# A change to a kernel

A Trainium2 kernel in raw Bass for eight cores. Each change is traced through the code before it is run; then its result is given, and at the end why.

## The inputs

The reference program's inputs, by name, type and shape, before any split over the cores:

~~~text
L0_attn_x: float32 [4, 4096, 1024]
L0_attn_A_ssm: float32 [1024, 16]
L0_attn_B_ssm: float32 [1024, 16]
L0_attn_C_ssm: float32 [1024, 16]
L0_attn_D_ssm: float32 [1024]
L0_attn_scale1: float32 [1024]
L0_attn_scale2: float32 [1024]
L0_attn_w1: float32 [1024, 4096]
L0_attn_b1: float32 [4096]
L0_attn_w2: float32 [4096, 1024]
L0_attn_b2: float32 [1024]
L0_ffn_g_shared: float32 [1024]
L0_ffn_W1_s: float32 [2, 1024, 4096]
L0_ffn_b1_s: float32 [2, 4096]
L0_ffn_W2_s: float32 [2, 4096, 1024]
L0_ffn_b2_s: float32 [2, 1024]
L0_ffn_g_routed: float32 [1024]
L0_ffn_W1_r: float32 [8, 1024, 4096]
L0_ffn_b1_r: float32 [8, 4096]
L0_ffn_W2_r: float32 [8, 4096, 1024]
L0_ffn_b2_r: float32 [8, 1024]
L0_ffn_centroids: float32 [1024, 8]
~~~

## The kernel

This version passes the check below. Parts that the changes do not touch are left out, as marked.

~~~python
import contextlib
import numpy as np
import ml_dtypes
import concourse.bass as bass
import concourse.mybir as mybir
from concourse.bass_utils import run_bass_kernel_spmd
F32 = mybir.dt.float32
BF16 = mybir.dt.bfloat16
AF = mybir.ActivationFunctionType
ALU = mybir.AluOpType
AX = mybir.AxisListType
D = 1024
G = 8
NS = 16
HID = 4096
NH = HID // 128
NER, NES = 8, 2
EPS_LN = 1e-5
EPS_RMS = 1e-6
EPS_FFN = 1.1920929e-7
TT = 512
NCORES = 8
U32 = mybir.dt.uint32
SLOTS = (4, 4, 4, 4, 4, 4, 3, 3, 2, 2, 2, 2, 1, 1, 1)
NI = len(SLOTS)
T0 = [sum(SLOTS[:i]) for i in range(NI + 1)]
NPT = T0[NI]
BT = 512
NSLOT = 8
NCH = 16
BATCH, SEQ = 4, 4096
CL = 16
CB = 64
NG4 = 32
def build_program(NT=4):
    TC = NT * TT
    NC = TC // CL
    NTG = TC // 128
    nc = bass.Bass("TRN2", target_bir_lowering=False)
    dr = {}
    def din(name, shape, dt=F32):
        dr[name] = nc.dram_tensor(name, list(shape), dt, kind="ExternalInput")
    din("x", (TC, D))
    din("xp", (TC, D))
    din("W1a", (NCH * 128, 2048))
    din("W2a", (NCH * 128, 2048))
    din("W1s", (NES * NCH * 128, 2048))
    din("W2s", (NES * NCH * 128, 2048))
    din("W1r", (NER * NCH * 128, 2048))
    din("W2r", (NER * NCH * 128, 2048))
    din("A_c", (128, 2048))
    din("B_c", (128, 2048))
    din("C_c", (128, 2048))
    din("A_t", (128, 128))
    din("B_t", (128, 128))
    din("C_t", (128, 128))
    din("s1_c", (128, 128))
    din("D_c", (128, 128))
    din("DTC", (128, 20))
    din("SHIFT", (128, CL * 128))
    din("SAMEQ", (128, 128))
    din("SAMEJ", (128, 128))
    din("SAMEJB", (128, 128), BF16)
    din("s2_r", (128, G))
    din("gs_r", (128, G))
    din("gr_r", (128, G))
    din("b1a_r", (128, NH))
    din("b1s_r", (128, NES * NH))
    din("b1r_t", (NER * 128, NH))
    din("b2r", (NER, D))
    din("b2a0", (128, D))
    din("b2s0", (128, D))
    din("b2s1", (128, D))
    din("cent_r", (128, G * NER))
    din("IDENT", (128, 128))
    din("ONESBF", (128, 128), BF16)
    din("IDENTB", (128, 128), BF16)
    din("TRI", (128, 128), BF16)
    din("IOTAS", (128, 96))
    out_h = nc.dram_tensor("out", [TC, D], F32, kind="ExternalOutput")
    z_d = nc.dram_tensor("z_d", [TC, D], F32, kind="Internal")
    xs_d = nc.dram_tensor("xs_d", [NPT * 128, D], BF16, kind="Internal")
    y_d = nc.dram_tensor("y_d", [NPT * 128, D], F32, kind="Internal")
    es = contextlib.ExitStack()
    with es:
        def sbt(name, shape, dt=F32):
            return es.enter_context(nc.sbuf_tensor(name, list(shape), dt))
        def sem(name):
            return es.enter_context(nc.semaphore(name))
        XB = sbt("XB", (128, 2 * G * TC))
        BIG = XB[:, 0:G * TC]
        XR = XB[:, G * TC:2 * G * TC]
        MXS = sbt("MXS", (128, 8192))
        SCR = sbt("SCR", (128, 9536))
        COEF = sbt("COEF", (128, 320))
        BIA = sbt("BIA", (128, (1 + NES) * NH))
        B1T = sbt("B1T", (128, 2 * NH))
        B2ROW = sbt("B2ROW", (128, D))
        CENT = sbt("CENT", (128, G * NER))
        IOT = sbt("IOT", (128, 96))
        IDE = sbt("IDE", (128, 128))
        IDB = sbt("IDB", (128, 128), BF16)
        TRI = sbt("TRIB", (128, 128), BF16)
        ONE = sbt("ONE", (128, 128), BF16)
        CONSTV = sbt("CONSTV", (128, 16))
        ps = [es.enter_context(nc.psum_tensor(f"ps{i}", [128, TT], F32))
              for i in range(8)]
        ld_ssm = sem("ld_ssm")
        ld_const = sem("ld_const")
        ld_x = [sem(f"ld_x{i}") for i in range(4)]
        st_z = [sem(f"st_z{i}") for i in range(4)]
        ld_zx = sem("ld_zx")
        ld_b2a = sem("ld_b2a")
        ld_ring = [sem(f"ld_ring{i}") for i in range(NSLOT)]
        ld_b2s = sem("ld_b2s")
        zero_xs = sem("zero_xs")
        put_xs = sem("put_xs")
        ld_xs = sem("ld_xs")
        ld_b1 = [sem("ld_b1_0"), sem("ld_b1_1")]
        ld_b2 = sem("ld_b2")
        st_y = [sem(f"st_y{i}") for i in range(4)]
        ld_y = [sem("ld_y0"), sem("ld_y1")]
        st_out = sem("st_out")
        dve_done = sem("dve_done")
        AT = {}
        act_set = sem("act_set")
        act_tc = sem("act_tc")
        act_sq = sem("act_sq")
        act_st = sem("act_st")
        act_norm = sem("act_norm")
        act_tw = sem("act_tw")
        act_z = sem("act_z")
        act_inv = sem("act_inv")
        act_mb = sem("act_mb")
        act_x = sem("act_x")
        act_st4 = sem("act_st4")
        act_acc = sem("act_acc")
        act_sig = sem("act_sig")
        act_u = sem("act_u")
        act_r = sem("act_r")
        pe_tc = sem("pe_tc")
        pe_sum = sem("pe_sum")
        pe_sq = sem("pe_sq")
        pe_v = sem("pe_v")
        pe_y = sem("pe_y")
        pe_zs = sem("pe_zs")
        pe_mt = sem("pe_mt")
        pe_xt = sem("pe_xt")
        pe_lg = sem("pe_lg")
        pe_cs = sem("pe_cs")
        pe_ut = sem("pe_ut")
        pe_rk = sem("pe_rk")
        pe_u1 = sem("pe_u1")
        pe_u2 = sem("pe_u2")
        pe_tr = sem("pe_tr")
        pe_r1 = sem("pe_r1")
        pe_r2 = sem("pe_r2")
        block = es.enter_context(nc.Block())
        CONSTS = (0.0, 1.0, -0.5, -1.0, EPS_LN, EPS_RMS, EPS_FFN)
        for i, val in enumerate(CONSTS):
            nc.const_aps.register(F32, float(val), CONSTV[:, i:i + 1])
        Vc = MXS[:, 0:2048]
        Tc = MXS[:, 2048:4096]
        Wc = MXS[:, 4096:6144]
        Ac = SCR[:, 0:2048]
        Bc = SCR[:, 2048:4096]
        Cc = SCR[:, 4096:6144]
        (S1C, DC, At, Bt, Ct, T1, T2) = [
            SCR[:, 6144 + 128 * i:6272 + 128 * i] for i in range(7)]
        SHIFT = MXS[:, 6144:8192]
        SAMEQ = SCR[:, 7288:7416]
        SAMEJ = SCR[:, 7416:7544]
        SAMEJB = SCR[:, 7544:7608].bitcast(BF16)
        DTN = SCR[:, 7608:7624]
        DTP = SCR[:, 7624:7625]
        J15 = SCR[:, 7625:7626]
        IS15 = SCR[:, 7626:7627]
        dA16 = SCR[:, 7640:7768]
        KV = SCR[:, 7768:7896]
        (MU, VAR_, VE_, RS_, QV_, NT2) = [
            SCR[:, 7896 + 256 * i:8152 + 256 * i] for i in range(6)]
        AAc = B2ROW[:, 0:256]
        ABc = B2ROW[:, 256:512]
        RR = B2ROW[:, 512:640]
        INV = B2ROW[:, 640:768]
        MS = B2ROW[:, 768:896]
        XBc = XB[:, :].rearrange("p (c g) -> p c g", g=128)
        XRc = XR.rearrange("p (c g) -> p c g", g=128)
        mbf = BIG[:, 0:8192].bitcast(BF16)
        ZER = SCR[:, 8192:9216]
        def sqx(i):
            o = 6144 + (i % 2) * 1024
            return MXS[:, o:o + 1024].bitcast(BF16).rearrange(
                "p (c g) -> p c g", g=32)
        def Te(g):
            o = (g % 16) * 128
            return SCR[:, o:o + 128]
        def We(g):
            o = 6144 + (g % 16) * 128
            return MXS[:, o:o + 128]
        def Ve(g):
            o = 4096 + (g % 8) * 128
            return SCR[:, o:o + 128]
        def Sb(g):
            o = 2048 + (g % 8) * 256
            return SCR[:, o:o + 256]
        def sqz(k):
            o = 5120 + (k % 2) * 256
            return SCR[:, o:o + 256].bitcast(BF16)
        def z4(k):
            return XRc[:, :, 4 * k:4 * k + 4]
        def chunks(h, q, c0, c1):
            o = h * G * TC + c0 * 128
            return XB[q * 16:(q + 1) * 16, o:o + (c1 - c0) * 128].rearrange(
                "p (c g) -> p c g", g=128)
        def rows(t, q, c0, c1):
            return t[c0 * CL:c1 * CL, q * 128:(q + 1) * 128].rearrange(
                "(c j) g -> j c g", j=CL)
        xn_bf = MXS[:, :].bitcast(BF16)
        xn_v = xn_bf.rearrange("p (dg t) -> p dg t", t=TC)
        def cv8(i):
            return COEF[:, 280 + i * G:280 + (i + 1) * G]
        MVB = 8192 + 1208
        R8 = [SCR[:, 8192 + 128 * i:8192 + 128 * (i + 1)] for i in range(7)]
        LG, SG, M1, M2, EX, TQ, CU = R8
        MB = SCR[:, 9088:9152].bitcast(BF16)
        MV = SCR[:, 9152:9184]
        ST6 = SCR[:, 9184:9208]
        C16 = [SCR[:, 9208 + 16 * i:9208 + 16 * (i + 1)] for i in range(16)]
        (VE, RS, NT_, QV, I4, AA, AB, S1, SB, G1, G2, DN, PF, P1F, P2F,
         SM) = C16
        P1U = P1F.bitcast(U32)
        P2U = P2F.bitcast(U32)
        CS8 = SCR[:, 9464:9472]
        NB8 = SCR[:, 9472:9480]
        CB8 = SCR[:, 9480:9488]
        BS8 = SCR[:, 9488:9496]
        EID = SCR[:, 9496:9511]
        IDX = COEF[:, 0:NI * NCH].bitcast(U32)
        BIX = COEF[:, 240:255].bitcast(U32)
        EIX = COEF[:, 255:270].bitcast(U32)
        IO8 = IOT[:, 0:8]
        CI = IOT[:, 23:39]
        SIZE = IOT[:, 40:55]
        BASE = IOT[:, 55:70]
        TIE = IOT[:, 70:78]
        K128 = IOT[:, 78:94]
        def g3(ap, e=8):
            return ap.rearrange("p (g e) -> p g e", e=e)
        def over_e(col, e=8):
            return col.unsqueeze(2).broadcast_to(
                [col.shape[0], col.shape[1], e])
        def over_g(row, g):
            return row.unsqueeze(1).broadcast_to(
                [row.shape[0], g, row.shape[1]])
        OH = XR[:, 14336:14456]
        SW = XR[:, 14456:14576]
        SC_ = XR[:, 14576:14696]
        RST = XR[:, 14696:14816]
        LO15 = XR[:, 14816:14831]
        PA = XR[:, 14848:15088]
        PB = XR[:, 15088:15328]
        PC = XR[:, 15328:15568]
        uh_all = XR[:, 0:8192].bitcast(BF16)
        uh_all = XR[:, 0:8192].bitcast(BF16)
        hR = XR[:, 0:8192].bitcast(BF16)
        hF = XR[:, 0:4096].bitcast(BF16)
        hS = XR[:, 8192:12288].bitcast(BF16)
        xs_sb = XR[:, 12288:14336].bitcast(BF16)
        B2T = XR[:, 12288:13312]
        XT = [XR[:, 8192:9216], XR[:, 9216:10240]]
        ZX = XR[:, 4096:12288]
        xgT = [XR[:, 14336:16384].bitcast(BF16),
               XR[:, 10240:12288].bitcast(BF16)]
        ygat = [[XR[:, (2 * a + b) * 1024:(2 * a + b + 1) * 1024]
                 for b in range(2)] for a in range(2)]
        MEAN = MV.rearrange("p (g c) -> p g c", c=2)[:, :, 0]
        VAR = MV.rearrange("p (g c) -> p g c", c=2)[:, :, 1]
        def uh(tg):
            return uh_all[:, tg * 1024:(tg + 1) * 1024]
        def acc(tg, dmh=None):
            if dmh is None:
                return BIG[:, tg * 1024:(tg + 1) * 1024]
            return BIG[:, tg * 1024 + dmh * 512:tg * 1024 + (dmh + 1) * 512]
        def ystage(s_):
            return XR[:, 8192 + s_ * 512:8192 + (s_ + 1) * 512]
        def ring(j):
            o = (j % NSLOT) * 1024
            return SCR[:, o:o + 1024].bitcast(BF16)
        def ps_bf(i):
            return ps[i][:, :].bitcast(BF16)
        NF = 8
        NU = NF + NES * 8
        NSSM = 13
        NCONST = 11
        DC_N = 40
        @block.vector
        def _(vector):
            n = [0]
            def done(ins, *key):
                ins.then_inc(dve_done, 1)
                n[0] += 1
                if key:
                    AT[key] = n[0]
            def own():
                vector.wait_ge(dve_done, n[0])
            def tt_(out, a, c, op, *key):
                own()
                done(vector.tensor_tensor(out, a, c, op), *key)
            def ts_(out, a, s1, s2, op0, op1, *key):
                own()
                done(vector.tensor_scalar(out, a, s1, s2, op0, op1), *key)
            def stt_(out, a, s, c, op0, op1, *key):
                own()
                done(vector.scalar_tensor_tensor(out, a, s, c, op0, op1),
                     *key)
# ... lines 317 to 347 left out
            for sb in range(4):
# ... lines 349 to 358 left out
                done(vector.reduce_sum(
                    va, ps[b0 + 1][:, :].rearrange("p (c g) -> p c g", g=8),
                    AX.X), "sums", sb)
                ts_(mu, mu, 1.0 / D, None, ALU.mult, ALU.bypass)
                tt_(nt, mu, mu, ALU.mult)
                stt_(va, va, 1.0 / D, nt, ALU.mult, ALU.subtract)
                ts_(ve, va, EPS_LN, None, ALU.add, ALU.bypass, "ve0", sb)
                own()
                done(vector.reciprocal(qv, ve))
# ... lines 368 to 384 left out
            def expand_v(k):
                if k >= 2:
                    vector.wait_ge(pe_v, k - 1)
                o = 4096 + (k % 2) * 512
                done(vector.tensor_tensor(
                    SCR[:, o:o + 512].rearrange("p (g q n) -> p g q n",
                                                q=G, n=NS),
                    gn3(Vc)[:, 4 * k:4 * k + 4, :].unsqueeze(2)
                    .broadcast_to([128, 4, G, NS]),
                    SAMEQ.rearrange("p (q n) -> p q n", n=NS).unsqueeze(1)
                    .broadcast_to([128, 4, G, NS]), ALU.mult), "ve", k)
            def add_y(k):
                vector.wait_ge(pe_y, k + 1)
                done(vector.tensor_tensor(
                    z4(k), z4(k), over_e(RR, 4), ALU.mult))
                own()
                done(vector.tensor_tensor(
                    z4(k), z4(k),
                    ps[4 + k % 3][:, :].rearrange("p (g c) -> p c g", g=4),
                    ALU.add), "z", k)
# ... lines 405 to 428 left out
            for blk in range(17):
                if blk < 16:
                    for c in range(8 * blk, 8 * blk + 2):
                        done(vector.tensor_scalar(
                            mbf[:, c * 128:(c + 1) * 128], XRc[:, c, :],
                            INV[:, c:c + 1], None, ALU.mult, ALU.bypass),
                            "mb", blk)
                if blk > 0:
# ... lines 437 to 491 left out
            done(vector.tensor_copy(CS8, ps[6][:, 0:8]), "cs")
            ts_(VE, VAR, EPS_LN, None, ALU.add, ALU.bypass, "ve")
            own()
            done(vector.reciprocal(QV, VE))
# ... lines 496 to 502 left out
            stt_(AB, MEAN, -1.0, AA, ALU.mult, ALU.mult)
            ts_(S1, RS, 1.0, None, ALU.add, ALU.bypass)
            stt_(SB, MEAN, -1.0, RS, ALU.mult, ALU.mult, "coef4")
            own()
# ... lines 507 to 539 left out
            vector.wait_ge(act_sig, 1)
            ts_(SG, SG, 1.0, None, ALU.add, ALU.bypass)
            own()
            done(vector.reciprocal(SG, SG))
# ... lines 544 to 577 left out
            for i, size in enumerate(SLOTS):
# ... lines 579 to 586 left out
                done(vector.max(TQ[:, 8:16], TQ[:, 0:8]))
                ts_(oh, TQ[:, 0:8], TQ[:, 8:9], None, ALU.is_equal,
                    ALU.bypass)
                stt_(NB8, oh, -float(size), NB8, ALU.mult, ALU.add)
# ... lines 591 to 607 left out
            done(vector.reduce_sum(EID, g3(SW), AX.X))
            stt_(IDX.rearrange("p (b c) -> p b c", c=NCH), over_e(EID, NCH),
                 float(NCH * 128), over_g(CI, NI), ALU.mult, ALU.add)
            ts_(BIX, EID, 128.0, CI[:, 0:1], ALU.mult, ALU.add)
            own()
# ... lines 613 to 637 left out
            def xg_evac(i):
                for tt in range(SLOTS[i]):
                    vector.wait_ge(pe_tr, T0[i] + tt + 1)
                    bank = (4 if i == 0 else 4 - 4 * ((i - 1) % 2)) + tt
                    done(vector.tensor_tensor(
                        xgT[i % 2].rearrange("p (dg t) -> p dg t", t=BT)
                        [:, :, tt * 128:(tt + 1) * 128],
                        ps_bf(bank).rearrange("p (dg t) -> p dg t", t=128),
                        over_e(cv8(4), 128), ALU.mult), "xg", i, tt)
# ... lines 647 to 670 left out
        def _(scalar):
# ... lines 672 to 696 left out
            for sb in range(4):
                c0 = sb * CB
                scalar.wait_ge(ld_x[sb], 128)
                for s_ in range(4):
                    i = 4 * sb + s_
# ... lines 702 to 724 left out
            def expand_tw(b):
# ... lines 726 to 732 left out
                o = (8 * b % 16) * 128
                for src, dst in ((Tc, SCR[:, o:o + 1024]),
                                 (Wc, MXS[:, 6144 + o:7168 + o])):
                    for q in range(G):
                        scalar.activation(
                            dst.rearrange(
                                "p (g q i) -> p g q i", q=G, i=CL)
                            [:, :, q, :],
                            src.rearrange("p (i g) -> p g i", g=128)
                            [:, 8 * b:8 * b + 8, :],
                            AF.Copy, scale=SAMEQ[:, q * CL:q * CL + 1]
                            ).then_inc(act_tw, 1)
            def square_z(k):
                scalar.wait_ge(dve_done, AT[("z", k)])
                if k >= 2:
                    scalar.wait_ge(pe_zs, k - 1)
                scalar.activation(
                    sqz(k).rearrange("p (c g) -> p c g", g=4), z4(k),
                    AF.Square).then_inc(act_z, 1)
# ... lines 752 to 837 left out
        def _(tensor):
# ... lines 839 to 846 left out
            for sb in range(4):
                c0 = sb * CB
                b0 = 2 * (sb % 2)
                tensor.wait_ge(ld_x[sb], 128)
                if sb >= 2:
                    tensor.wait_ge(dve_done, AT[("sums", sb - 2)])
# ... lines 853 to 867 left out
            def to_states(k):
                tensor.wait_ge(dve_done, AT[("ve", k)])
                if k >= 2:
                    tensor.wait_ge(dve_done, AT[("scan", k - 2)])
                for gi in range(4):
                    g = 4 * k + gi
                    ins = tensor.matmul(
                        ps[2 * (k % 2) + gi // 2][:, (gi % 2) * 256:
                                                  (gi % 2 + 1) * 256],
                        Ve(g), XBc[:, :, g], start=True, stop=True)
                ins.then_inc(pe_v, 1)
            def sum_squares(k):
                tensor.wait_ge(act_z, k + 1)
                tensor.matmul(ps[7][:, :], SAMEJB, sqz(k), start=(k == 0),
                              stop=(k == NG4 - 1)).then_inc(pe_zs, 1)
# ... lines 883 to 909 left out
                tensor.wait_ge(act_mb, 6 * (blk + 1))
                if blk >= 4:
                    tensor.wait_ge(dve_done, AT[("mT", blk - 4)])
                for c in range(8):
                    ins = tensor.transpose(
                        ps_bf(4 + blk % 4)[:, c * 128:(c + 1) * 128],
                        mbf[:, (8 * blk + c) * 128:(8 * blk + c + 1) * 128],
                        IDB[:, :])
                ins.then_inc(pe_mt, 1)
            def unit(u):
                hid = hF if u < NF else hS
                for kind in range(2):
                    j = u * 4 + kind
                    tensor.wait_ge(ld_ring[j % NSLOT], 16 * (j // NSLOT + 1))
                    w1c = ring(j)
                    for hs in range(2):
                        for tq in range(NT):
                            l = (kind * 2 + hs) * NT + tq
                            k = u * 16 + l
                            if k >= 4:
                                tensor.wait_ge(act_u, k - 3)
                            if kind == 0 and hs == 0 and u == 0:
                                tensor.wait_ge(dve_done,
                                               AT[("mT", tq * 4 + 3)])
                            if kind == 0 and hs == 0 and u == NF:
                                tensor.wait_ge(dve_done,
                                               AT[("xnT", tq * 4 + 3)])
                            last = None
                            for dg in range(G):
                                last = tensor.matmul(
                                    ps[l % 4][:, :],
                                    w1c[:, dg * 256 + hs * 128:
                                        dg * 256 + (hs + 1) * 128],
                                    xn_bf[:, dg * TC + tq * TT:
                                          dg * TC + (tq + 1) * TT],
                                    start=(dg == 0), stop=(dg == G - 1))
                            last.then_inc(pe_u1, 1)
                if u == NF:
                    tensor.wait_ge(dve_done, AT[("mb",)])
                    tensor.matmul(ps[4][:, 0:128], TRI[:, :], MB,
                                  start=True, stop=True)
                    tensor.matmul(ps[5][:, 0:128], ONE[:, :], MB,
                                  start=True, stop=True).then_inc(pe_rk, 1)
                    tensor.wait_ge(dve_done, AT[("rank",)])
                for dmh in range(2):
                    j = u * 4 + 2 + dmh
                    tensor.wait_ge(ld_ring[j % NSLOT], 16 * (j // NSLOT + 1))
                    w2c = ring(j)
                    for tg in range(NTG):
                        k = u * 32 + dmh * 16 + tg
                        if dmh == 0 and tg % 4 == 0:
                            tensor.wait_ge(act_u, u * 16 + 12 + tg // 4 + 1)
                        if k >= 4:
                            tensor.wait_ge(dve_done, AT[("u2", k - 4)])
                        last = None
                        for hsub in range(4):
                            last = tensor.matmul(
                                ps[4 + k % 4][:, :],
                                hid[:, hsub * TC + tg * 128:
                                    hsub * TC + (tg + 1) * 128],
                                w2c[:, hsub * 512:(hsub + 1) * 512],
                                start=(hsub == 0), stop=(hsub == 3))
                        last.then_inc(pe_u2, 1)
            for u in range(NF):
                unit(u)
            tensor.wait_ge(dve_done, AT[("ones32",)])
            tensor.wait_ge(act_u, NF * 16)
            last = None
            for dg in range(G):
                last = tensor.matmul(ps[6][:, 0:8], EX,
                                     CENT[:, dg * 8:(dg + 1) * 8],
                                     start=(dg == 0), stop=(dg == G - 1))
            last.then_inc(pe_cs, 1)
            def logits(tg):
                tensor.wait_ge(act_x, 2 * tg + 2)
                if tg >= 2:
                    tensor.wait_ge(dve_done, AT[("lgraw", tg - 2)])
                last = None
                for dg in range(G):
                    last = tensor.matmul(
                        ps[4 + tg % 2][:, 0:8],
                        XT[tg % 2][:, dg * 128:(dg + 1) * 128],
                        CENT[:, dg * 8:(dg + 1) * 8],
                        start=(dg == 0), stop=(dg == G - 1))
                last.then_inc(pe_lg, 1)
            for tg in range(NTG):
                b0 = (tg % 2) * 2
                if tg >= 2:
                    tensor.wait_ge(act_x, 2 * (tg - 1))
                for dg in range(G):
                    ins = tensor.transpose(
                        ps[b0 + dg // 4][:, (dg % 4) * 128:
                                         (dg % 4 + 1) * 128],
                        acc(tg)[:, dg * 128:(dg + 1) * 128], IDE[:, :])
                ins.then_inc(pe_xt, 1)
                if tg > 0:
                    logits(tg - 1)
            logits(NTG - 1)
            for tg in range(NTG):
                tensor.wait_ge(dve_done, AT[("uh", tg)])
                if tg >= 2:
                    tensor.wait_ge(dve_done, AT[("xnT", tg - 2)])
                else:
                    tensor.wait_ge(dve_done, AT[("cs",)])
                for dg in range(G):
                    ins = tensor.transpose(
                        ps_bf(6 + tg % 2)[:, dg * 128:(dg + 1) * 128],
                        uh(tg)[:, dg * 128:(dg + 1) * 128], IDB[:, :])
                ins.then_inc(pe_ut, 1)
            for u in range(NF, NU):
                unit(u)
            def transposes(i, bank):
                tensor.wait_ge(ld_xs, 16 * (i + 1))
                for tt in range(SLOTS[i]):
                    for dg in range(G):
                        ins = tensor.transpose(
                            ps_bf(bank + tt)[:, dg * 128:(dg + 1) * 128],
                            xs_sb[:, tt * 1024 + dg * 128:
                                  tt * 1024 + (dg + 1) * 128], IDB[:, :])
                    ins.then_inc(pe_tr, 1)
            tensor.wait_ge(dve_done, AT[("u2", NU * 32 - 1)])
            tensor.wait_ge(act_u, NU * 16)
            transposes(0, 4)
            for i in range(NI):
                base = 4 * (i % 2)
                other = 4 - base
                j0 = NU * 4 + i * 32
                tensor.wait_ge(dve_done, AT[("xg", i, SLOTS[i] - 1)])
                if i > 0:
                    tensor.wait_ge(dve_done, AT[("y", i - 1, 0)])
                for hc in range(NCH):
                    j = j0 + hc
                    tensor.wait_ge(ld_ring[j % NSLOT], 16 * (j // NSLOT + 1))
                    w1c = ring(j)
                    for hs in range(2):
                        hsub = hc * 2 + hs
                        if hsub >= 4:
                            tensor.wait_ge(act_r, i * NH + hsub - 3)
                        last = None
                        for dg in range(G):
                            last = tensor.matmul(
                                ps[base + hsub % 4][:, 0:128 * SLOTS[i]],
                                w1c[:, dg * 256 + hs * 128:
                                    dg * 256 + (hs + 1) * 128],
                                xgT[i % 2][:, dg * BT:
                                           dg * BT + 128 * SLOTS[i]],
                                start=(dg == 0), stop=(dg == G - 1))
                        last.then_inc(pe_r1, 1)
                    if hc == 11 and i + 1 < NI:
                        if i > 0:
                            tensor.wait_ge(dve_done, AT[("y", i - 1, 1)])
                        transposes(i + 1, other)
                if i + 1 < NI:
                    tensor.wait_ge(dve_done, AT[("xg", i + 1, SLOTS[i + 1] - 1)])
                elif i > 0:
                    tensor.wait_ge(dve_done, AT[("y", i - 1, 1)])
                for dmh in range(2):
                    bank = other if dmh == 0 else base
                    if dmh == 1:
                        tensor.wait_ge(act_r, (i + 1) * NH)
                    for h4 in range(8):
                        j = j0 + NCH + dmh * 8 + h4
                        tensor.wait_ge(ld_ring[j % NSLOT],
                                       16 * (j // NSLOT + 1))
                        w2c = ring(j)
                        last = None
                        for hq in range(4):
                            hsub = h4 * 4 + hq
                            if dmh == 0:
                                tensor.wait_ge(act_r, i * NH + hsub + 1)
                            for tt in range(SLOTS[i]):
                                last = tensor.matmul(
                                    ps[bank + tt][:, :],
                                    hR[:, hsub * BT + tt * 128:
                                       hsub * BT + (tt + 1) * 128],
                                    w2c[:, hq * 512:(hq + 1) * 512],
                                    start=(hsub == 0), stop=(hsub == NH - 1))
                        last.then_inc(pe_r2, 1)
        @block.gpsimd
        def _(gpsimd):
            gpsimd.wait_ge(pe_zs, NG4)
            def freed(j):
                if j < NU * 4:
                    u, kind = j // 4, j % 4
                    if kind < 2:
                        gpsimd.wait_ge(pe_u1, u * 16 + (kind + 1) * 8)
                    else:
                        gpsimd.wait_ge(pe_u2, u * 32 + (kind - 1) * 16)
                else:
                    i, kind = (j - NU * 4) // 32, (j - NU * 4) % 32
                    if kind < NCH:
                        gpsimd.wait_ge(pe_r1, i * NH + (kind + 1) * 2)
                    else:
                        gpsimd.wait_ge(pe_r2, i * 16 + kind - NCH + 1)
            def put_rows():
                gpsimd.wait_ge(dve_done, AT[("idx",)])
                gpsimd.wait_ge(zero_xs, 16 * NPT)
                for tg in range(NTG):
                    for pu in (P1U, P2U):
                        gpsimd.indirect_dma_start(
                            out=xs_d[:, :],
                            out_offset=bass.IndirectOffsetOnAxis(
                                ap=pu[:, tg:tg + 1], axis=0),
                            in_=uh(tg), in_offset=None
                            ).then_inc(put_xs, 16)
            for u in range(NU):
                e, c = u // 8, u % 8
                for kind in range(4):
                    j = u * 4 + kind
                    if j >= NSLOT:
                        freed(j - NSLOT)
                    ch = c * 2 + kind if kind < 2 else (kind - 2) * 8 + c
                    if u < NF:
                        src = dr["W1a" if kind < 2 else "W2a"]
                    else:
                        src = dr["W1s" if kind < 2 else "W2s"]
                        ch += (e - 1) * NCH
                    gpsimd.dma_start(out=ring(j),
                                     in_=src[ch * 128:(ch + 1) * 128, :]
                                     ).then_inc(ld_ring[j % NSLOT], 16)
                if u == NF + 2:
                    put_rows()
            for i in range(NI):
                j0 = NU * 4 + i * 32
                if i >= 2:
                    gpsimd.wait_ge(act_r, (i - 1) * NH)
                gpsimd.indirect_dma_start(
                    out=B1T[:, (i % 2) * NH:(i % 2 + 1) * NH],
                    out_offset=None, in_=dr["b1r_t"][:, :],
                    in_offset=bass.IndirectOffsetOnAxis(
                        ap=BIX[:, i:i + 1], axis=0)
                    ).then_inc(ld_b1[i % 2], 16)
                for hc in range(NCH):
                    j = j0 + hc
                    freed(j - NSLOT)
                    gpsimd.indirect_dma_start(
                        out=ring(j), out_offset=None, in_=dr["W1r"][:, :],
                        in_offset=bass.IndirectOffsetOnAxis(
                            ap=IDX[:, i * NCH + hc:i * NCH + hc + 1], axis=0)
                        ).then_inc(ld_ring[j % NSLOT], 16)
                if i == 0:
                    gpsimd.wait_ge(dve_done, AT[("acc0", NTG - 1)])
                else:
                    gpsimd.wait_ge(dve_done, AT[("y", i - 1, 1)])
                gpsimd.indirect_dma_start(
                    out=B2ROW[:, :], out_offset=None, in_=dr["b2r"][:, :],
                    in_offset=bass.IndirectOffsetOnAxis(
                        ap=EIX[:, i:i + 1], axis=0)
                    ).then_inc(ld_b2, 16)
                for kk in range(NCH):
                    j = j0 + NCH + kk
                    freed(j - NSLOT)
                    gpsimd.indirect_dma_start(
                        out=ring(j), out_offset=None, in_=dr["W2r"][:, :],
                        in_offset=bass.IndirectOffsetOnAxis(
                            ap=IDX[:, i * NCH + kk:i * NCH + kk + 1], axis=0)
                        ).then_inc(ld_ring[j % NSLOT], 16)
            for s_ in range(4):
                gpsimd.wait_ge(st_y[s_], 16 * ((2 * NPT + 3 - s_) // 4))
            for tg in range(NTG):
                if tg >= 2:
                    gpsimd.wait_ge(dve_done, AT[("out", tg - 2)])
                for kk, pu in enumerate((P1U, P2U)):
                    gpsimd.indirect_dma_start(
                        out=ygat[tg % 2][kk], out_offset=None,
                        in_=y_d[:, :],
                        in_offset=bass.IndirectOffsetOnAxis(
                            ap=pu[:, tg:tg + 1], axis=0)
                        ).then_inc(ld_y[tg % 2], 16)
        @block.sync
        def _(sync):
            def put_y(i):
                for dmh in range(2):
                    for tt in range(SLOTS[i]):
                        k = 2 * T0[i] + dmh * SLOTS[i] + tt
                        r0 = (T0[i] + tt) * 128
                        sync.wait_ge(dve_done, AT[("y", i, dmh)]
                                     - SLOTS[i] + 1 + tt)
                        sync.dma_start(
                            out=y_d[r0:r0 + 128, dmh * 512:(dmh + 1) * 512],
                            in_=ystage(k % 4)).then_inc(st_y[k % 4], 16)
            for dst, src in [
                    (Ac, dr["A_c"][:, :]),
                    (Bc, dr["B_c"][:, :]),
                    (Cc, dr["C_c"][:, :]),
                    (At, dr["A_t"][:, :]),
                    (Bt, dr["B_t"][:, :]),
                    (Ct, dr["C_t"][:, :]),
                    (S1C, dr["s1_c"][:, :]),
                    (DC, dr["D_c"][:, :]),
                    (SCR[:, 7608:7628], dr["DTC"][:, :]),
                    (SHIFT, dr["SHIFT"][:, :]),
                    (SAMEQ, dr["SAMEQ"][:, :]),
                    (SAMEJ, dr["SAMEJ"][:, :]),
                    (SAMEJB, dr["SAMEJB"][:, :])]:
                sync.dma_start(out=dst, in_=src).then_inc(ld_ssm, 16)
            for sb in range(4):
                src = dr["xp" if sb < 2 else "x"]
                lo = (sb % 2) * CB
                for q in range(G):
                    sync.dma_start(
                        out=chunks(sb // 2, q, lo, lo + CB),
                        in_=rows(src, q, lo, lo + CB)).then_inc(ld_x[sb], 16)
            for dst, src in [
                    (IDE[:, :], dr["IDENT"][:, :]),
                    (IDB[:, :], dr["IDENTB"][:, :]),
                    (TRI[:, :], dr["TRI"][:, :]),
                    (IOT[:, :], dr["IOTAS"][:, :]),
                    (CENT[:, :], dr["cent_r"][:, :]),
                    (ONE[:, :], dr["ONESBF"][:, :]),
                    (cv8(1), dr["s2_r"][:, :]),
                    (cv8(3), dr["gs_r"][:, :]),
                    (cv8(4), dr["gr_r"][:, :]),
                    (BIA[:, 0:NH], dr["b1a_r"][:, :]),
                    (BIA[:, NH:(1 + NES) * NH], dr["b1s_r"][:, :])]:
                sync.dma_start(out=dst, in_=src).then_inc(ld_const, 16)
            sync.wait_ge(dve_done, AT[("z", NG4 - 1)])
            for b in range(4):
                for q in range(G):
                    sync.dma_start(
                        out=rows(z_d, q, 32 * b, 32 * b + 32),
                        in_=chunks(1, q, 32 * b, 32 * b + 32)
                        ).then_inc(st_z[b], 16)
            sync.wait_ge(dve_done, AT[("mT", 15)])
            sync.dma_start(out=B2ROW[:, :], in_=dr["b2a0"][:, :]
                           ).then_inc(ld_b2a, 16)
            for b in range(4):
                sync.wait_ge(st_z[b], 128)
            for b in range(4):
                if b > 0:
                    sync.wait_ge(dve_done, AT[("zx", b + 1)])
                for t, src in ((0, z_d), (1, dr["x"])):
                    sync.dma_start(
                        out=ZX[:, t * 4096:(t + 1) * 4096].rearrange(
                            "p (t d) -> p t d", d=D),
                        in_=src[b * 512:(b + 1) * 512, :].rearrange(
                            "(t p) d -> p t d", p=128)
                        ).then_inc(ld_zx, 16)
                if b == 0:
                    sync.wait_ge(dve_done, AT[("zeros",)])
                    for i in range(NPT):
                        sync.dma_start(
                            out=xs_d[i * 128:(i + 1) * 128, :],
                            in_=ZER[:, 0:512].bitcast(BF16)
                            ).then_inc(zero_xs, 16)
            sync.wait_ge(dve_done, AT[("u2", 31)])
            sync.wait_ge(dve_done, AT[("zx", 5)])
            sync.dma_start(out=B2ROW[:, :], in_=dr["b2s0"][:, :]
                           ).then_inc(ld_b2s, 16)
            sync.dma_start(out=B2T, in_=dr["b2s1"][:, :]
                           ).then_inc(ld_b2s, 16)
            sync.wait_ge(put_xs, 2 * NTG * 16)
            for i in range(NI):
                if i > 0:
                    sync.wait_ge(pe_tr, T0[i])
                else:
                    sync.wait_ge(dve_done, AT[("b2sum",)])
                sync.dma_start(
                    out=xs_sb[:, 0:SLOTS[i] * D].rearrange(
                        "p (t d) -> p t d", d=D),
                    in_=xs_d[T0[i] * 128:T0[i + 1] * 128, :].rearrange(
                        "(t p) d -> p t d", p=128)).then_inc(ld_xs, 16)
                if i > 0:
                    put_y(i - 1)
            put_y(NI - 1)
            sync.wait_ge(st_out, 16 * NTG)
        return nc
def _prep_shared(inp):
    f32 = np.float32
    r = {}
    rs = lambda a: np.ascontiguousarray(a)
    A = np.asarray(inp["L0_attn_A_ssm"], f32)
    B = np.asarray(inp["L0_attn_B_ssm"], f32)
    C = np.asarray(inp["L0_attn_C_ssm"], f32)
    rep = lambda M: rs(np.repeat(M.reshape(G, 128 * NS), CL, axis=0))
    tra = lambda M: rs(M.reshape(G, 128, NS).transpose(0, 2, 1)
                       .reshape(128, 128))
    vecc = lambda v: rs(np.repeat(np.asarray(v, f32).reshape(G, 128), CL,
                                  axis=0))
    r["A_c"], r["B_c"], r["C_c"] = rep(A), rep(B), rep(C)
    r["A_t"], r["B_t"], r["C_t"] = tra(A), tra(B), tra(C)
    r["s1_c"] = vecc(inp["L0_attn_scale1"])
    r["D_c"] = vecc(inp["L0_attn_D_ssm"])
    vec8 = lambda v: rs(np.asarray(v, f32).reshape(G, 128).T)
    r["s2_r"] = vec8(inp["L0_attn_scale2"])
    r["gs_r"] = vec8(inp["L0_ffn_g_shared"])
    r["gr_r"] = vec8(inp["L0_ffn_g_routed"])
    r["b1a_r"] = rs(np.asarray(inp["L0_attn_b1"], f32).reshape(NH, 128).T)
    r["b1s_r"] = rs(np.asarray(inp["L0_ffn_b1_s"], f32)
                    .reshape(NES, NH, 128).transpose(2, 0, 1)
                    .reshape(128, NES * NH))
    r["b1r_t"] = rs(np.asarray(inp["L0_ffn_b1_r"], f32)
                    .reshape(NER, NH, 128).transpose(0, 2, 1)
                    .reshape(NER * 128, NH))
    r["b2r"] = np.asarray(inp["L0_ffn_b2_r"], f32)
    b2s = np.asarray(inp["L0_ffn_b2_s"], f32)
    r["b2s0"] = rs(np.broadcast_to(b2s[0:1], (128, D)))
    r["b2s1"] = rs(np.broadcast_to(b2s[1:2], (128, D)))
    r["b2a0"] = rs(np.broadcast_to(np.asarray(inp["L0_attn_b2"], f32)[None, :],
                                   (128, D)))
    r["cent_r"] = rs(np.asarray(inp["L0_ffn_centroids"], f32)
                     .reshape(G, 128, NER).transpose(1, 0, 2)
                     .reshape(128, G * NER))
    lay1 = lambda a: rs(np.asarray(a, f32).reshape(-1, G, 128, NCH, 256)
                        .transpose(0, 3, 2, 1, 4).reshape(-1, 2048))
    lay2 = lambda a: rs(np.asarray(a, f32).reshape(-1, 8, 4, 128, 2, 512)
                        .transpose(0, 4, 1, 3, 2, 5).reshape(-1, 2048))
    r["W1a"] = lay1(inp["L0_attn_w1"])
    r["W2a"] = lay2(inp["L0_attn_w2"])
    r["W1s"] = lay1(inp["L0_ffn_W1_s"])
    r["W2s"] = lay2(inp["L0_ffn_W2_s"])
    r["W1r"] = lay1(inp["L0_ffn_W1_r"])
    r["W2r"] = lay2(inp["L0_ffn_W2_r"])
    r["IDENTB"] = np.eye(128, dtype=f32).astype(ml_dtypes.bfloat16)
    r["TRI"] = np.triu(np.ones((128, 128), f32), 1).astype(ml_dtypes.bfloat16)
    io = np.zeros((128, 96), f32)
    io[:, 0:8] = np.arange(8)
    io[:, 23:39] = np.arange(16)[None, :] * 128 + np.arange(128)[:, None]
    io[:, 40:55] = 128 * np.array(SLOTS)
    io[:, 55:70] = 128 * np.array(T0[:NI])
    io[:, 70:78] = -np.arange(8) / 1024.0
    io[:, 78:94] = 128 * np.arange(16)
    r["IOTAS"] = io
    r["IDENT"] = np.eye(128, dtype=f32)
    r["ONESBF"] = np.ones((128, 128), dtype=ml_dtypes.bfloat16)
    import math as _m
    dt = np.exp(np.linspace(_m.log(0.001), _m.log(0.1), NS)).astype(f32)
    j = np.arange(128) % CL
    q = np.arange(128) // CL
    dtc = np.zeros((128, 20), f32)
    dtc[:, 0:NS] = dt
    dtc[:, 16] = dt[j]
    dtc[:, 17] = CL - 1 - j
    dtc[:, 18] = j == CL - 1
    r["DTC"] = dtc
    i = np.arange(CL)
    r["SHIFT"] = rs(((q[:, None, None] == q[None, None, :])
                     & (j[:, None, None] == j[None, None, :] + CL - 1
                        - i[None, :, None]))
                    .astype(f32).reshape(128, CL * 128))
    r["SAMEQ"] = (q[:, None] == q[None, :]).astype(f32)
    r["SAMEJ"] = (j[:, None] == j[None, :]).astype(f32)
    r["SAMEJB"] = r["SAMEJ"].astype(ml_dtypes.bfloat16)
    return r
def kernel(**inputs):
    TC = 2048
    NT = TC // TT
# ... lines 1357 to 1368 left out
    outs = [res.results[c]["out"] for c in range(NCORES)]
    return np.concatenate(outs, axis=0).reshape(BATCH, SEQ, D)
~~~

## The check

Each version is built for the chip and then run in the instruction-level simulator with its race detector on. The run must end, and the outputs must be finite and agree with the reference within bounds. A version can fail by a data race, a semaphore race, a deadlock, NaN or inf, wrong values, a read of memory that it has not written, or a refusal by the build. The simulator fills memory that was never written with NaN and refuses most reads of bytes that still belong to an earlier tile.

## Change 1, to the kernel above

~~~diff
--- before.py
+++ after.py
@@ -80,6 +80,8 @@
     out_h = nc.dram_tensor("out", [TC, D], F32, kind="ExternalOutput")
     z_d = nc.dram_tensor("z_d", [TC, D], F32, kind="Internal")
     xs_d = nc.dram_tensor("xs_d", [NPT * 128, D], BF16, kind="Internal")
+    W2b = nc.dram_tensor("W2b", [NER * NCH * 128, 2048], BF16,
+                         kind="Internal")
     y_d = nc.dram_tensor("y_d", [NPT * 128, D], F32, kind="Internal")
     es = contextlib.ExitStack()
     with es:
@@ -114,6 +116,7 @@
         ld_ring = [sem(f"ld_ring{i}") for i in range(NSLOT)]
         ld_b2s = sem("ld_b2s")
         zero_xs = sem("zero_xs")
+        copy_w = [sem(f"copy_w{i}") for i in range(6)]
         put_xs = sem("put_xs")
         ld_xs = sem("ld_xs")
         ld_b1 = [sem("ld_b1_0"), sem("ld_b1_1")]
@@ -1087,6 +1090,21 @@
                         last.then_inc(pe_r2, 1)
         @block.gpsimd
         def _(gpsimd):
+            ncopy = [0]
+            def copies(n):
+                for _ in range(n):
+                    k = ncopy[0]
+                    if k == 128:
+                        return
+                    if k >= 6:
+                        gpsimd.wait_ge(copy_w[k % 6], 16 * (k // 6))
+                    r0, dst, src = k * 128, W2b, "W2r"
+                    gpsimd.dma_start(
+                        out=dst[r0:r0 + 128, :],
+                        in_=dr[src][r0:r0 + 128, :]).then_inc(copy_w[k % 6], 16)
+                    ncopy[0] += 1
+            gpsimd.wait_ge(ld_x[3], 128)
+            copies(40)
             gpsimd.wait_ge(pe_zs, NG4)
             def freed(j):
                 if j < NU * 4:
@@ -1127,8 +1145,11 @@
                     gpsimd.dma_start(out=ring(j),
                                      in_=src[ch * 128:(ch + 1) * 128, :]
                                      ).then_inc(ld_ring[j % NSLOT], 16)
+                    copies(1)
                 if u == NF + 2:
                     put_rows()
+            for k in range(6):
+                gpsimd.wait_ge(copy_w[k], 16 * ((128 + 5 - k) // 6))
             for i in range(NI):
                 j0 = NU * 4 + i * 32
                 if i >= 2:
@@ -1160,7 +1181,7 @@
                     j = j0 + NCH + kk
                     freed(j - NSLOT)
                     gpsimd.indirect_dma_start(
-                        out=ring(j), out_offset=None, in_=dr["W2r"][:, :],
+                        out=ring(j), out_offset=None, in_=W2b[:, :],
                         in_offset=bass.IndirectOffsetOnAxis(
                             ap=IDX[:, i * NCH + kk:i * NCH + kk + 1], axis=0)
                         ).then_inc(ld_ring[j % NSLOT], 16)
~~~

### Trace

1. The diff, hunk by hunk.
 - Hunk 1 adds the Internal DRAM tensor `W2b`, shape [NER*NCH*128, 2048] = [16384, 2048], BF16.
 - Hunk 2 adds six semaphores, `copy_w[0..5]`.
 - Hunk 3, at the head of the gpsimd stream, adds `ncopy`, `copies(n)`, a wait on `ld_x[3]` and `copies(40)`.
 - Hunk 4 adds `copies(1)` after each ring load of the unit loop, and after that loop six waits on `copy_w`.
 - Hunk 5 changes the source of the routed W2 gather from `dr["W2r"]` (F32) to `W2b` (BF16).

2. Does the copy fill all of `W2b`, and within bounds? Copy k writes rows `r0:r0 + 128` with `r0 = k * 128`. Copy 0 covers rows 0-127, copy 64 covers 8192-8319, and copy 127 covers 16256-16383. `W2r` is declared `(NER * NCH * 128, 2048)`, which is 16384 rows too, so both sides match in shape. 128 copies cover every row exactly once.

3. Are 128 copies really issued? `copies(40)` issues k = 0..39. The unit loop runs NU = 8 + 2*8 = 24 units with 4 kinds each, so `copies(1)` is called 96 times. 40 + 96 = 136, and the test `if k == 128: return` stops the last eight calls. After load j the next index is 40 + j, so j = 0 issues copy 40, j = 44 issues copy 84, and j = 87 issues copy 127. Calls for j = 88..95 return without a DMA. `ncopy` is a list, so the nested function updates it legally.

4. Can two increments on one `copy_w` semaphore confuse a wait? The skill warns that two DMAs in flight sharing one semaphore can fill each other's count. Copy k uses `copy_w[k % 6]` and first waits for `16 * (k // 6)`.
 - k = 6: slot 0, one earlier copy (0), wait 16.
 - k = 40: slot 4, earlier copies 4, 10, 16, 22, 28, 34, which is six; 40 // 6 = 6, wait 96.
 - k = 127: slot 1, 127 // 6 = 21 earlier copies, wait 336.
 Each wait asks for everything posted so far on that slot, so at most one copy per semaphore is in flight. No intermediate count can satisfy a wait. Nothing clears these semaphores, and gpsimd alone waits on them.

5. Do the final waits match the issue counts? `16 * ((128 + 5 - k) // 6)` gives 133//6 = 22 for k = 0, 132//6 = 22 for k = 1, then 131, 130, 129 and 128 over 6, all 21. The sum is 22 + 22 + 4*21 = 128. Slot 0 holds copies 0..126 in steps of six, which is 22; slot 1 ends at 127, also 22; slots 2 to 5 hold 21 each. Every wait is reachable, and each asks for the full count.

6. Is the read of `W2b` ordered after its writes? The skill states that DMAs through one queue or engine are not ordered, so queue position alone would not do. All the gathers with `in_=W2b[:, :]` stand inside `for i in range(NI)`, after the six waits, on the same issuing engine. Full counts mean that all 16384 rows have landed before the first gather is issued. No copy is issued after them, so no write meets a later read. A detector that treats the indirect source as the whole tensor is satisfied by the same waits.

7. Are the gather's values and types unchanged? Previously `W2r` rows in F32 were cast into `ring(j)`, a BF16 view of 1024 F32 words, hence [128, 2048] BF16. Now the cast occurs in the plain copy, and the gather moves 2048 BF16 values per row. The index `IDX[:, i * NCH + kk]` is EID*2048 + kk*128 + p, at most 7*2048 + 15*128 + 127 = 16383, inside `W2b`. The same single rounding happens once. The W1 gather still reads F32 `W1r`, whose tensor is untouched.

8. Is the copy an operand the engine allows? It casts F32 to BF16 during DMA, which the skill ties to SWDGE, issued from GpSimd; these are `gpsimd.dma_start`. Both ends are DRAM, and shapes agree at [128, 2048]. Existing loads such as `W1a` to `ring(j)` perform the same cast with an SBUF destination. Rows are contiguous, 8 KiB read and 4 KiB written, so descriptors are few and long. Descriptor overflow is named as a hang cause for the Pool queue; the six semaphores bound the copies to six outstanding, beside at most eight ring loads, each of 128 long rows. Nothing printed shows a count near a limit.

9. Can the new waits hang? `gpsimd.wait_ge(ld_x[3], 128)`: sync issues G = 8 loads for sb = 3, with 16 each, so 128 is reached, and no printed wait precedes those loads on sync. Scalar and tensor wait on the same value, which a further waiter does not disturb. In `copies`, the waits concern only earlier gpsimd DMAs, which depend on no engine. `pe_zs` is waited for after 40 copies; its producers need sync loads and compute engines, and no gpsimd work is printed before that point. Hence no cycle at the start.

10. Does a copy wait hold up something that itself holds up the copy? In the unit loop `copies(1)` follows the ring load's issue. A delayed copy delays the next `freed(j - NSLOT)` and load, but copy progress needs nothing from TensorE. `put_rows` at u = 10 runs as before. At the six waits, gpsimd is delayed before the first `B1T` gather and W1 ring gathers; the last copy was issued at j = 87, and its completion is independent. The routed loop's consumers simply wait longer on `ld_ring`.

11. Do the early copies touch SBUF in use during the scan phase? Source and destination are DRAM, so `SCR`, `MXS` and the ring slots are not touched. The ring loads themselves remain behind `wait_ge(pe_zs, NG4)`. No PSUM is involved.

12. Names and resources: `W2b` is a handle in the closure; `dr[src]` with `src = "W2r"` exists; the local `_` in the loop does not disturb the block function. Six semaphores on top of the roughly seventy in the listing remain under the 256 on the core, of which some are reserved. `W2b` is 64 MiB of DRAM and needs no host input, so the omitted lines of `kernel` do not have to supply it.

13. Weighing: no fault follows from the printed lines. The riskiest new access is the indirect read of `W2b` by the first W2 gather of i = 0; `gpsimd.wait_ge(copy_w[k], 16 * ((128 + 5 - k) // 6))` closes it with exact counts. What remains is a builder objection to a casting DRAM-to-DRAM copy, for which the code gives no sign. The forecast is a pass.

Verdict before the run: it passes the check (chance of passing: 91 in 100).

### Result

The version passed the check. It also gave the right result on a Trainium2 chip.

## Why change 1 passed

A near version failed with a semaphore race:

~~~text
SemaphoreRace: Pool (I-23833) waits for semaphore $122 copy_w >= 16, which can be met by Pool (I-23827) (incremented it to 16) and also by Pool (I-23832) (incremented it to 96): on hardware the wait may pass after either.
~~~

From that version to this one:

~~~diff
--- before.py
+++ after.py
@@ -117,5 +117,5 @@
         ld_b2s = sem("ld_b2s")
         zero_xs = sem("zero_xs")
-        copy_w = sem("copy_w")
+        copy_w = [sem(f"copy_w{i}") for i in range(6)]
         put_xs = sem("put_xs")
         ld_xs = sem("ld_xs")
@@ -1098,9 +1098,9 @@
                         return
                     if k >= 6:
-                        gpsimd.wait_ge(copy_w, 16 * (k - 5))
+                        gpsimd.wait_ge(copy_w[k % 6], 16 * (k // 6))
                     r0, dst, src = k * 128, W2b, "W2r"
                     gpsimd.dma_start(
                         out=dst[r0:r0 + 128, :],
-                        in_=dr[src][r0:r0 + 128, :]).then_inc(copy_w, 16)
+                        in_=dr[src][r0:r0 + 128, :]).then_inc(copy_w[k % 6], 16)
                     ncopy[0] += 1
             gpsimd.wait_ge(ld_x[3], 128)
@@ -1149,5 +1149,6 @@
                 if u == NF + 2:
                     put_rows()
-            gpsimd.wait_ge(copy_w, 16 * 128)
+            for k in range(6):
+                gpsimd.wait_ge(copy_w[k], 16 * ((128 + 5 - k) // 6))
             for i in range(NI):
                 j0 = NU * 4 + i * 32
~~~

The easiest place to break was the throttle inside `copies`, which keeps six copies in flight. The near version counted all of them on one semaphore: `gpsimd.wait_ge(copy_w, 16 * (k - 5))`. At k = 6 that waits for 16 while copies 0 to 5 are outstanding and can bring the count to 96. The message says exactly this: the wait for `copy_w >= 16` can be met by the increment to 16 and also by the one to 96. DMAs finish in no fixed order, so 16 does not say that copy 0 has landed.

Here the pair `gpsimd.wait_ge(copy_w[k % 6], 16 * (k // 6))` and `.then_inc(copy_w[k % 6], 16)` leaves one copy in flight per semaphore. At k = 6 the only increment on `copy_w[0]` is copy 0's, and the wait asks for all of it. The rule comes from the message, and the DMA page of the Trainium skill agrees: one semaphore per in-flight slot.

The gathers from `W2b` are held by `gpsimd.wait_ge(copy_w[k], 16 * ((128 + 5 - k) // 6))`, which asks for 22, 22, 21, 21, 21 and 21 copies, 128 in all. Every row has landed before the first gather is issued.

The trace in hindsight. The forecast was right. Step 4 decided it, with steps 5 and 6 for the final waits; the recounts hold: 96 at k = 40, 336 at k = 127, and 128 copies in total.

Step 12's "roughly seventy in the listing" holds: the printed `sem(...)` calls before the change make 67 semaphores, and the six new ones bring them to 73. That is under the 256 on the core, of which some are reserved. Step 8's tally is incomplete: the 32 scatters of `put_rows` go out on the same queue after unit 10 and may be outstanding beside the copies and ring loads.

Step 8 left open whether the casting DRAM-to-DRAM copy would be accepted, and step 13 repeated it; the result settles that for the build, and the chip run gave the right result. Step 9 rested partly on left-out scalar and tensor lines for the producers of `pe_zs`; the finished run settles that too.

To carry over. When a change keeps several DMAs in flight behind a counted throttle, check that each wait asks for everything posted so far on its semaphore, save increments ordered after those it counts, and that the final waits sum to the number of DMAs issued.
